# A change to a kernel

A Trainium2 kernel in raw Bass. Each change is traced through the code before it is run; then its result is given, and at the end why.

## The inputs

From the reference program:

~~~python
kernel_name = 'mk_gps_d2_gnn_r16_015d8a'
~~~

The reference program's inputs, by name, type and shape:

~~~text
x: float32 [6250, 256]
src: int32 [100000]
dst: int32 [100000]
edge_weight: float32 [100000]
L0_gnn_W1: float32 [256, 512]
L0_gnn_b1: float32 [512]
L0_gnn_W2: float32 [512, 256]
L0_gnn_b2: float32 [256]
L0_mix_Wq: float32 [256, 256]
L0_mix_Wk: float32 [256, 256]
L0_mix_Wv: float32 [256, 256]
L0_mix_Wm: float32 [256, 256]
L0_mix_W1: float32 [512, 512]
L0_mix_W2: float32 [512, 256]
L0_mix_g1: float32 [256]
L0_mix_b1: float32 [256]
L0_mix_g2: float32 [256]
L0_mix_b2: float32 [256]
L0_ffn_router_w: float32 [32, 256]
L0_ffn_router_b: float32 [32]
L0_ffn_W1: float32 [32, 256, 64]
L0_ffn_b1: float32 [32, 64]
L0_ffn_W2: float32 [32, 64, 256]
L0_ffn_b2: float32 [32, 256]
L1_gnn_weight: float32 [256, 256]
L1_mix_Wq: float32 [4, 256, 256]
L1_mix_Wk: float32 [4, 256, 256]
L1_mix_Wv: float32 [4, 256, 256]
L1_mix_Wo: float32 [4, 256, 256]
L1_mix_bo: float32 [4, 256]
L1_mix_ln1_g: float32 [4, 256]
L1_mix_ln1_b: float32 [4, 256]
L1_mix_W1: float32 [4, 256, 1024]
L1_mix_b1: float32 [4, 1024]
L1_mix_W2: float32 [4, 1024, 256]
L1_mix_b2: float32 [4, 256]
L1_mix_ln2_g: float32 [4, 256]
L1_mix_ln2_b: float32 [4, 256]
L1_ffn_router_w1: float32 [256, 128]
L1_ffn_router_b1: float32 [128]
L1_ffn_router_w2: float32 [128, 6]
L1_ffn_router_b2: float32 [6]
L1_ffn_expert_w1: float32 [6, 256, 256]
L1_ffn_expert_b1: float32 [6, 256]
L1_ffn_expert_w2: float32 [6, 256, 256]
L1_ffn_expert_b2: float32 [6, 256]
L1_ffn_expert_w3: float32 [6, 256, 256]
L1_ffn_expert_b3: float32 [6, 256]
~~~

## The kernel

This version passes the check below. Parts that the changes do not touch are left out, as marked.

~~~python
from contextlib import ExitStack
import concourse.bass as bass
from concourse import mybir
from concourse.alu_op_type import AluOpType as ALU
F32 = mybir.dt.float32
BF16 = mybir.dt.bfloat16
I32 = mybir.dt.int32
U32 = mybir.dt.uint32
ACT = mybir.ActivationFunctionType
AX = mybir.AxisListType
N, D, E = 6250, 256, 100000
T = 125
NT = N // T
# ... lines 14 to 20 stand in the diff
HEADS, DH = 8, 32
LAYERS = 4
# ... lines 23 to 26 left out
SCALE = DH ** -0.25
LOWEST = -3.0e38
# ... lines 29 to 36 stand in the diff
    return [">" + x for x in names]
KINDS = {
# ... lines 39 to 81 left out
class Stages:
    def __init__(self, sem, engine):
        self.sem, self.base, self.names, self.ahead = sem, {}, {}, {}
        self.phase, self.next, self.begun = None, 0, 0
        at = 0
# ... lines 87 to 93 left out
    def done(self, phase, stage, i, s=1):
        names, early = self.names[phase], self.ahead[phase]
        if stage in early:
            if first(i):
                return self.sem, self.base[phase] + 2 * early.index(stage) + s + 1
            i = i - 1
        at = self.base[phase] + 2 * len(early) + 2 * names.index(stage) + s + 1
        return self.sem, i * (2 * len(names)) + at
    def add(self, phase, stage, slots, s=None):
# ... lines 103 to 106 left out
        if self.begun < 2 * len(early):
            assert early[self.begun // 2] == stage, stage
            self.begun += n
            return self.sem, n
# ... lines 111 to 121 left out
        return self.sem, n + skipped
    def all(self, phase):
        return self.sem, self.base[phase]
class Transfers:
    def __init__(self, sems, phases):
        self.sems, self.phases = sems, phases
    def done(self, phase, i, s):
        before = self.phases.index(phase) * (NP - s)
        return self.sems[s], 16 * i + 16 * (before + 1)
# ... lines 131 to 153 left out
def pairs_ahead(engine, load, store):
# ... lines 155 to 157 left out
    with engine.Fori(1, NP - 2) as i:
# ... lines 159 to 163 left out
def first(i):
    return isinstance(i, int) and i == 0
def build(nc, a, out):
    ctx = ExitStack()
    with ctx:
        def sb(name, shape, dt=F32):
            return ctx.enter_context(nc.sbuf_tensor("sb_" + name, shape, dt))
        def sem(name):
            return ctx.enter_context(nc.semaphore(name))
        def dram(name, shape, dt=F32):
            return nc.dram_tensor("scratch_" + name, shape, dt).ap()
# ... lines 175 to 181 stand in the diff
        agg_all = sb("AGG", [128, NT * (D + 1)])
        XM = xm_all[0:T, :].rearrange("p (t n) -> p t n", n=D)
        AGG = agg_all[0:T, :].rearrange("p (t n) -> p t n", n=D + 1)
        work = {n: sb("work_" + n, [128, 2, 512]) for n in ("XC", "ZT", "QT", "KT", "TM", "FT", "QF")}
        VT = sb("VT", [T, 2, 2, 2, 129])
        HT = sb("HT", [128, 2, 8, CH])
        W0 = sb("W0", [128, 2048])
        W1 = sb("W1", [128, 4096])
        rows = sb("rows", [128, RING, D + 1])
# ... lines 191 to 204 stand in the diff
        MM = sb("MM", [128, 2, D])
        rowA, rowB = sb("rowA", [T, D]), sb("rowB", [T, D])
        rowR, rowS = sb("rowR", [T, NEXP]), sb("rowS", [T, NEXP1])
        STAT, MV = sb("STAT", [T, 2, 2, 6]), sb("MV", [T, 2, 2, 2])
        RV, RY, RT = (sb(n, [T, 2, 2]) for n in ("RV", "RY", "RT"))
        DN = sb("DN", [T, 2, 16])
        KM = sb("KM", [128, 2, 2])
        NM, NEG, AL, RUN = (sb(n, [128, 2]) for n in ("NM", "NEG", "AL", "RUN"))
        LG, OH = sb("LG", [T, 2, 2, NEXP]), sb("OH", [T, 2, 2, NEXP])
        MX, IXF = sb("MX", [T, 2, 2, 8]), sb("IXF", [T, 2, 2, 8])
        IX = sb("IX", [T, 2, 2, 8], U32)
        LM, GD, GA, GB = (sb(n, [T, 2, 2]) for n in ("LM", "GD", "GA", "GB"))
        DG, DY, DT = (sb(n, [T, NT]) for n in ("DG", "DY", "DT"))
        zero = sb("zero", [T, 1])
        grT, gendT = sb("grT", [NT, 1]), sb("gendT", [NT, 1])
# ... lines 220 to 223 left out
        col_at, at = {}, 0
        for name, source in vectors.items():
# ... lines 226 to 230 left out
        cols = sb("cols", [128, at])
# ... lines 232 to 247 left out
        bank = [ctx.enter_context(nc.psum_tensor(f"bank{n}", [128, 512], F32)) for n in range(8)]
        PA, PB, PC = ([bank[3 * s + n] for s in range(2)] for n in range(3))
        PSUMS = bank[6:8]
# ... lines 251 to 254 left out
        def part(region, at, k, n):
            return region[:, at:at + k * n].rearrange("p (k n) -> p k n", k=k)
# ... lines 257 to 259 left out
        w0_gnn1, w0_gnn2 = part(W0, 0, 2, 512), part(W0, 1024, 4, D)
        w1_gnn = part(W0, 0, 2, D)
        w0_m, w0_mix1, w0_mix2 = part(W1, 0, 2, D), part(W1, 512, 4, 512), part(W1, 2560, 4, D)
        w1_up, w1_down = part(W1, 0, 2, 1024), part(W1, 2048, 8, D)
        w0_up, w0_down = part(agg_all, 0, 2, NEXP * HEXP), part(agg_all, 4096, 16, D)
# ... lines 265 to 269 left out
        bexp0 = W1[0:NEXP, 2048:2048 + D]
        bexp1 = W1[0:NEXP1, 0:D]
        GT = W1[0:8, 256:256 + 2 * CH].rearrange("p (s n) -> p s n", s=2)
        P8, G1, G2 = (W1[0:T, at:at + 32].rearrange("p (s t e) -> p s t e", s=2, t=2) for at in (768, 800, 832))
        vector_rows, router_rows = HT[0:n_cols, 1, 0, 0:128], HT[0:NEXP, 1, 2:4, 0:128]
        w0_router = sb("w0_router", [128, 2, NEXP])
        w1_exp = [[part(W1, 1024 + 512 * (2 * m + e), 2, D) if e < 2 else part(agg_all, 512 * (NEXP1 * m + e), 2, D)
# ... lines 277 to 292 stand in the diff
        def transfers(name, phases):
            return Transfers([sem(f"{name}_{s}") for s in range(2)], phases)
# ... lines 295 to 304 left out
        weights_loaded = {p: sem("weights_" + p.replace(".", "_")) for p in PHASES}
        weights_loaded["rest"] = sem("weights_rest")
        weight_loads = {}
        consts_loaded = sem("consts_loaded")
        consts_made = sem("consts_made")
        consts_turned = sem("consts_turned")
        edges_loaded = sem("edges_loaded")
        blanked = sem("blanked")
        context_step = sem("context_step")
        sort_step = sem("sort_step")
# ... lines 315 to 322 stand in the diff
        onehot_made = sem("onehot_made")
        group_added = sem("group_added")
        agg_zeroed = sem("agg_zeroed")
        degree_step = sem("degree_step")
        def wait(engine, mark):
            engine.wait_ge(*mark)
        def hold(engine):
            engine.nop(nofuse=True)
# ... lines 331 to 337 left out
                        wait(engine, mark)
        CONTEXTS = ["A0"] + [f"A1.{n}" for n in range(LAYERS)]
# ... lines 340 to 350 stand in the diff
            def load(phase, *moves):
                for dst, source in moves:
                    sp.dma_start(dst, source).then_inc(weights_loaded[phase], 16)
# ... lines 354 to 363 stand in the diff
                if len(v.shape) == 2:
                    v = v.rearrange("l n -> (l n)")
# ... lines 366 to 372 left out
            def load_a0(i, slots):
                for s in slots:
                    if not first(i):
                        wait(sp, dve_done.done("A0", "z", i - 1, s))
                    sp.dma_start(XC[s], tiles(a["x"])[:, bass.ds(4 * i + 2 * s, 2), :])\
# ... lines 378 to 397 left out
            def load_b0(i, slots):
                for s in slots:
                    if not first(i):
                        wait(sp, pe_done.done("B0", "qT", i - 1, s))
                    sp.dma_start(QT[s], tiles(q0_d)[:, bass.ds(4 * i + 2 * s, 2), :])\
                        .then_inc(q_loaded.sems[s], 16)
                for s in slots:
                    if not first(i):
                        wait(sp, pe_done.done("B0", "h1", i - 1, s))
                    sp.dma_start(FT[s], xT_d[bass.ds(2 * i + s, 1), :, :].rearrange("u p (k n) -> p (u k) n", k=2))\
                        .then_inc(f_loaded.sems[s], 16)
                for s in slots:
                    if not first(i):
                        wait(sp, dve_done.done("B0", "r", i - 1, s))
                    sp.dma_start(ZT[s], tiles(xn0_d)[:, bass.ds(4 * i + 2 * s, 2), :])\
                        .then_inc(z_loaded.sems[s], 16)
                    sp.dma_start(XC[s], tiles(a["x"])[:, bass.ds(4 * i + 2 * s, 2), :])\
                        .then_inc(x_loaded.sems[s], 16)
            def store_b0(i, slots):
                for s in slots:
                    wait(sp, dve_done.done("B0", "r", i, s))
# ... lines 419 to 430 stand in the diff
            def load_c0a(i, slots):
                for s in slots:
                    if not first(i):
                        wait(sp, dve_done.done("C0a", "h", i - 1, s))
                    sp.dma_start(ZT[s], tiles(xn0_d)[:, bass.ds(4 * i + 2 * s, 2), :])\
                        .then_inc(z_loaded.sems[s], 16)
                for s in slots:
                    if not first(i):
                        wait(sp, dve_done.done("C0a", "x1", i - 1, s))
                    sp.dma_start(XC[s], tiles(r_d)[:, bass.ds(4 * i + 2 * s, 2), :])\
# ... lines 441 to 447 left out
            sp.dma_start(pos1_again, pos1_d).then_inc(unspilled, 16)
            sp.dma_start(rec1_again, rec1_d).then_inc(unspilled, 16)
# ... lines 450 to 517 left out
        def _(pool):
# ... lines 519 to 533 left out
            made(nc.gpsimd.memset(srec[:], 0.0))
            pool.wait_ge(consts_made, 8)
            made(nc.gpsimd.memset(srec[:, :, 1:2], -1.0))
            pool.wait_ge(consts_made, 9)
            for e in range(2):
                pool.dma_start(sorted_d[e].rearrange("(p t) c -> p t c", p=128), srec[:]).then_inc(blanked, 16)
            made(nc.gpsimd.iota(iota_t[:], pattern=[[1, T]], base=0, channel_multiplier=0,
                                allow_small_or_imprecise_dtypes=True))
            made(nc.gpsimd.iota(iota32[:], pattern=[[1, NEXP]], base=0, channel_multiplier=0,
# ... lines 543 to 546 left out
            pool.wait_ge(consts_made, 14)
            for h in range(4):
# ... lines 549 to 604 stand in the diff
                wait(pool, mark)
            gather(0, xn0_d)
# ... lines 607 to 618 left out
        def _(act):
            def move(dst, source, func=ACT.Copy, **k):
                return nc.scalar.activation(dst, source, func, **k)
            act.wait_ge(consts_turned, 1)
            move(cols[:], PC[0][:, 0:n_cols]).then_inc(consts_turned, 1)
# ... lines 624 to 681 left out
            def copy_turned(i, slots):
                for s in slots:
# ... lines 684 to 686 left out
                    move(QF[s], pfeat(PSUMS[s])).then_inc(*act_done.add("C0b", "zT", slots, s))
# ... lines 688 to 767 left out
            def body_c1b(i, slots):
# ... lines 769 to 775 left out
                def layer(e, m):
                    P, name = (PB, PC)[m], "ab"[m]
# ... lines 778 to 800 left out
        def _(dve):
# ... lines 802 to 811 left out
            def norm(phase, i, slots, source, pre="", ready=None):
# ... lines 813 to 822 left out
                for s in slots:
                    self_wait(phase, pre + "stats", i, s)
                    for t in range(2):
                        if t == 0:
                            hold(dve)
# ... lines 828 to 836 left out
            def normed(s, dst, x, t):
                return nc.vector.tensor_scalar(dst[:, t, :], x[:, t, :], MV[:, s, t, 0:1], RY[:, s, t:t + 1],
# ... lines 839 to 847 stand in the diff
                count = [count]
                def step(ins):
                    ins.then_inc(sort_step, 1)
                    count[0] += 1
                    dve.wait_ge(sort_step, count[0])
                return step
            def sort_prepare(e):
                key, other = ((src_i, dst_i), (dst_i, src_i))[e]
# ... lines 856 to 866 stand in the diff
                else:
# ... lines 868 to 897 stand in the diff
                step(nc.vector.tensor_tensor_scan(gend, gr, tmp[:, 0:NT], 0.0, ALU.add, ALU.add))
                step(nc.vector.tensor_tensor(base, gend, gr, ALU.subtract))
# ... lines 900 to 940 stand in the diff
            def begin_a0(i, slots):
                norm("A0", i, slots, lambda s: XC[s], ready=lambda s: wait(dve, x_loaded.done("A0", i, s)))
# ... lines 943 to 947 left out
                    normed(s, ZT[s], XC[s], 1).then_inc(*dve_done.add("A0", "z", slots, s))
# ... lines 949 to 955 stand in the diff
                        .then_inc(*dve_done.add("A0", "kmin", slots, s))
# ... lines 957 to 962 left out
                for name, x, P in (("k", KT, PB), ("q", QT, PA)):
                    for s in slots:
                        wait(dve, act_done.done("A0", name + "exp", i, s))
                        nc.vector.scalar_tensor_tensor(x[s], ptok(P[s]), 0.0, x[s], ALU.max, ALU.add)\
                            .then_inc(*dve_done.add("A0", name, slots, s))
                for s in slots:
# ... lines 969 to 971 left out
                    elif not first(i):
# ... lines 973 to 979 stand in the diff
                if phase == "A0":
                    for k in range(2):
                        ins = nc.vector.tensor_scalar(KD[:, k, :], ident[:], CTX[:, k, 128:129], None, ALU.mult)
                    ins.then_inc(context_step, 1)
                    for k in range(2):
                        ins = nc.vector.scalar_tensor_tensor(CN[:, k, :], CTX[:, k, 0:128], float(N), blocks[:],
                                                             ALU.mult, ALU.mult)
                else:
                    nc.vector.reciprocal(KR[:], CTX[:, :, 128:129]).then_inc(context_step, 1)
                    wait(dve, context(phase, "scaled"))
                    for k in range(2):
                        ins = nc.vector.scalar_tensor_tensor(CN[:, k, :], CTX[:, k, 0:128], KR[:, k, :], blocks[:],
                                                             ALU.mult, ALU.mult)
                ins.then_inc(context_step, 1)
                wait(dve, context(phase, "ready"))
                nc.vector.memset(RUN[:], LOWEST)
# ... lines 996 to 1001 stand in the diff
            nc.vector.tensor_tensor(rowB[:], rowB[:], rowC, ALU.add).then_inc(degree_step, 1)
            dve.wait_ge(degree_step, 1)
            def begin_b0(i, slots):
                for s in slots:
# ... lines 1006 to 1008 left out
                    nc.vector.tensor_tensor(TM[s], QT[s], both(KSB), ALU.mult)\
# ... lines 1010 to 1021 left out
                for s in slots:
                    self_wait("B0", "denrec", i, s)
                    nc.vector.tensor_tensor(heads(QT[s]), heads(QT[s]), per_head(s), ALU.mult)\
                        .then_inc(*dve_done.add("B0", "q", slots, s))
            def body_b0(i, slots, after):
                norm("B0", i, slots, lambda s: ptok(PB[s]), ready=lambda s: wait(dve, pe_done.done("B0", "msg", i, s)))
                for s in slots:
                    normed(s, TM[s], ptok(PB[s]), 0)
# ... lines 1030 to 1036 stand in the diff
                    if not first(i):
                        wait(dve, k_stored.done("B0", i - 1, s))
                    nc.vector.tensor_tensor(KT[s], ZT[s], XC[s], ALU.add)\
                        .then_inc(*dve_done.add("B0", "ox", slots, s))
                for s in slots:
# ... lines 1042 to 1048 stand in the diff
                    normed(s, TM[s], ptok(PA[s]), 0)
                    normed(s, TM[s], ptok(PA[s]), 1).then_inc(*dve_done.add("B0", "oz", slots, s))
                for s in slots:
                    self_wait("B0", "oz", i, s)
                    nc.vector.tensor_tensor(TM[s], TM[s], both(rowA[:]), ALU.mult)\
                        .then_inc(*dve_done.add("B0", "og", slots, s))
                for s in slots:
                    self_wait("B0", "og", i, s)
# ... lines 1057 to 1064 stand in the diff
            def one_hots(e, turn, u0, u1):
                for u in range(u0, u1):
                    dve.wait_ge(row_free, turn * RING + (e * NS + u + 1))
                    at = turn * RING + u
                    nc.vector.tensor_scalar(onehot[:, u, :], iota_t[:],
                                            srec[:, bass.ds(at, 1), 1:2].rearrange("p t u -> p (t u)"),
                                            srec[:, bass.ds(at, 1), 2:3].rearrange("p t u -> p (t u)"),
                                            ALU.is_equal, ALU.mult).then_inc(onehot_made, 1)
            def add_groups(e, turn, g0, g1):
                for g in range(g0, g1):
                    b = dve.value_load(gblk[0:1, e, bass.ds(turn * GROUPS + g, 1)], min_val=0, max_val=NT - 1)
                    dve.wait_ge(row_free, turn * RING + (e * NS + RING + 2 * g + 2))
                    dve.wait_ge(group_added, turn * GROUPS + (e * NG + 2 + g))
                    sums = AGG[:, bass.ds(b, 1), :]
                    nc.vector.tensor_tensor(sums, sums, PSUMS[g % 2][0:T, 0:D + 1].rearrange("p (u n) -> p u n", u=1),
# ... lines 1080 to 1088 left out
            def sum_edges(e):
# ... lines 1090 to 1096 left out
                dve.wait_ge(group_added, (e + 1) * NG + 2)
# ... lines 1098 to 1186 left out
            for n in range(LAYERS):
# ... lines 1188 to 1194 left out
                def body_a1(i, slots, after, phase=f"A1.{n}", begin=begin_a1):
# ... lines 1196 to 1240 left out
                    for k in range(2):
                        ins = nc.vector.scalar_tensor_tensor(CTX[:, k, :], CTX[:, k, :], AL[:, k:k + 1],
                                                             PC[0][:, 256 * k:256 * k + 129], ALU.mult, ALU.add)
# ... lines 1244 to 1249 left out
                pairs_next(dve, begin_a1, body_a1)
                self_wait(f"A1.{n}", "ctx", NP - 1)
# ... lines 1252 to 1259 stand in the diff
                        wait(dve, pe_done.done(phase, "att", i, s))
                        nc.vector.tensor_tensor(state(i, s), state(i, s), ptok(PB[s]), ALU.add)\
# ... lines 1262 to 1266 left out
                    norm(phase, i, slots, lambda s: state(i, s),
                         ready=lambda s: (self_wait(phase, "bo", i, s), hold(dve)))
# ... lines 1269 to 1273 left out
                def body_b1(i, slots, after, phase=f"B1.{n}", begin=begin_b1):
                    if phase == "B1.0":
                        n_tiles = 2 * len(slots)
                        nc.vector.tensor_copy(AGG[:, bass.ds(4 * i, n_tiles), :],
                                              zero[:].rearrange("p (t n) -> p t n", t=1)
                                              .to_broadcast([T, n_tiles, D + 1])).then_inc(agg_zeroed, 1)
# ... lines 1280 to 1296 left out
            dve.wait_ge(group_added, 2 * NG + 2)
            enter(dve, "C1a")
            count = [1]
            def mark(k, ins):
                ins.then_inc(degree_step, 1)
                count[0] += 1
                dve.wait_ge(degree_step, count[0])
# ... lines 1304 to 1396 left out
        def _(pe):
# ... lines 1398 to 1403 left out
            def tokens(dst, source, w, k0=0, k1=2, begin=True, end=True):
                for k in range(k0, k1):
                    for t in range(2):
                        ins = nc.tensor.matmul(dst[:, t, :], source[:, k, T * t:T * t + T], w[:, k, :],
# ... lines 1408 to 1410 left out
            def hidden(dst, w, b0, sources):
                for b in range(2):
                    n = 0
                    for source, k0 in sources:
                        for k in range(2):
                            ins = nc.tensor.matmul(dst[:, b, :], w[:, k0 + k, 128 * (b0 + b):128 * (b0 + b) + 128],
                                                   source[:, k, :], start=(n == 0), stop=(n == 2 * len(sources) - 1))
# ... lines 1418 to 1433 stand in the diff
                for u in range(2 * g0, 2 * g1):
                    pe.wait_ge(gathered[u], turn * 16 + (16 * (e * NS // RING + 1)))
                    pe.wait_ge(onehot_made, turn * RING + (e * NS + u + 1))
                    if u % 2 == 0:
                        pe.wait_ge(group_added, turn * GROUPS + (e * NG + u // 2 + 1))
                    nc.tensor.matmul(PSUMS[u // 2 % 2][0:T, 0:D + 1], onehot[:, u, :], rows[:, u, :],
                                     start=(u % 2 == 0), stop=(u % 2 == 1)).then_inc(row_free, 1)
# ... lines 1441 to 1444 left out
            def sum_edges(e):
                with pe.Fori(0, NS // RING) as i:
# ... lines 1447 to 1537 left out
            def body_c0a(i, slots):
# ... lines 1539 to 1543 left out
                for h, P in enumerate((PB, PC)):
                    for s in slots:
# ... lines 1546 to 1549 left out
                        hidden(pfeat(P[s]), w0_gnn1, 2 * h, ((FT[s], 0),)).then_inc(*pe_done.add("C0a", f"h{h}", slots, s))
# ... lines 1551 to 1555 left out
            def turn_z(i, slots):
                for s in slots:
# ... lines 1558 to 1560 left out
                    turn_tok(pfeat(PSUMS[s]), ZB[s]).then_inc(*pe_done.add("C0b", "zT", slots, s))
# ... lines 1562 to 1582 left out
            def body_c0b(i, slots, after):
                def up(p):
                    for s in slots:
# ... lines 1586 to 1592 left out
                        P = pfeat((PB, PC)[p % 2][s])
# ... lines 1594 to 1800 left out
~~~

## The check

Each version is built for the chip and then run in the instruction-level simulator with its race detector on. The run must end, and the outputs must be finite and agree with the reference within bounds. A version can fail by a data race, a semaphore race, a deadlock, NaN or inf, wrong values, a read of memory that it has not written, or a refusal by the build. The simulator fills memory that was never written with NaN and refuses most reads of bytes that still belong to an earlier tile.

## Change 1, to the kernel above

~~~diff
--- before.py
+++ after.py
@@ -14,7 +14,11 @@
 CH = 2 * T
 NC = N // CH
 NP = (NC + 1) // 2
-EC = E // T
+P = 128
+EM = E // P
+EC = EM + 1
+LAST = E - P * EM
+FIRST_COLUMNS = 96
 GR = 256
 NG = (E + NT * (GR - 1)) // GR
 NS = 2 * NG
@@ -29,8 +33,10 @@
 ROUND = 12582912.0
 GUESS = 0x5F3759DF
 MASKED = 1e30
+SECOND = 1024.0
+PADDING = 1 << 24
 RING = 8
-assert T * EC == E and NC % 2 == 1 and NS % (2 * RING) == 0 and EC % (2 * RING) == 0
+assert 0 < LAST <= P and NC % 2 == 1 and NS % RING == 0
 RSQRT = ["var", "bits", "half", "guess"] + [f"newton{n}{x}" for n in range(3) for x in "abc"]
 LN = ["stats", "mean"] + RSQRT
 def ahead(*names):
@@ -175,7 +181,7 @@
         xn0_d, r_d, x2_d, xn1_d, q0_d = (dram(n, [N, D]) for n in ("xn0", "r", "x2", "xn1", "q0"))
         xT_d, qT_d = (dram(n, [NC, 128, 2 * CH]) for n in ("xT", "qT"))
         sorted_d = [dram(f"sorted{e}", [128 * NS, 3]) for e in range(2)]
-        rec1_d, pos1_d = dram("rec1", [T, EC * 3]), dram("pos1", [T, EC], U32)
+        rec1_d, pos1_d = dram("rec1", [P, EC * 3]), dram("pos1", [P, EC], U32)
         def tiles(x):
             return x.rearrange("(t p) n -> p t n", p=T)
         xm_all = sb("XM", [128, NT * D])
@@ -191,14 +197,12 @@
         onehot = work["TM"][:, :, :].rearrange("p s n -> p (s n)")[:, 0:RING * T].rearrange("p (u n) -> p u n", n=T)
         srec = sb("srec", [128, NS, 3])
         gblk = sb("gblk", [1, 2, NG], I32)
-        ring_idx = sb("ring_idx", [128, 2, RING], U32)
-        ring_rec = sb("ring_rec", [T, 2, RING * 3])
         ident = sb("ident", [128, 128])
         ones = sb("ones", [128, 128])
         lower = sb("lower", [128, 128])
         blocks = sb("blocks", [128, 128])
         iota_t = sb("iota_t", [128, T])
-        iota_b = sb("iota_b", [T, NT])
+        iota_b = sb("iota_b", [P, NT])
         iota32 = sb("iota32", [T, NEXP])
         CTX = sb("CTX", [128, 2, 129])
         KR = sb("KR", [128, 2, 1])
@@ -277,16 +281,18 @@
                    for e in range(NEXP1)] for m in range(3)]
         w1_rh, w1_router = part(W0, 512, 2, 128), part(W0, 768, 1, NEXP1)
         def xs(n, w=1):
-            return xm_all[0:T, n * EC:(n + w) * EC]
+            return xm_all[:, n * EC:(n + w) * EC]
         src_i, dst_i, ew = xs(0).bitcast(I32), xs(1).bitcast(I32), xs(2)
         pos = [xs(3).bitcast(U32), xs(7).bitcast(U32)]
         rec = [xs(4, 3), xs(8, 3)]
-        keyf, blk, is_b, scan, rank, start, lane, tmp = (agg_all[0:T, n * EC:(n + 1) * EC] for n in range(8))
+        keyf, blk, is_b, scan, rank, start, lane, tmp = (agg_all[:, n * EC:(n + 1) * EC] for n in range(8))
+        half, odd, step_of = keyf, lane, start
         iota_g = agg_all[0:NT, 8 * EC:8 * EC + NG]
         gcmp = agg_all[0:NT, 8 * EC + NG:8 * EC + 2 * NG]
-        tot, gr, gend, base = (agg_all[0:T, n:n + NT] for n in range(8 * EC + 2 * NG, 8 * EC + 2 * NG + 4 * NT, NT))
-        pos1_again = agg_all[0:T, 8192:8192 + EC].bitcast(U32)
-        rec1_again = agg_all[0:T, 8192 + EC:8192 + 4 * EC]
+        tot, gr, gend, base, packed = (agg_all[:, n:n + NT]
+                                       for n in range(8 * EC + 2 * NG, 8 * EC + 2 * NG + 5 * NT, NT))
+        pos1_again = agg_all[:, 8192:8192 + EC].bitcast(U32)
+        rec1_again = agg_all[:, 8192 + EC:8192 + 4 * EC]
         pe_done = Stages(sem("psum_filled"), "pe")
         act_done = Stages(sem("act_stage_done"), "act")
         dve_done = Stages(sem("dve_stage_done"), "dve")
@@ -315,8 +321,8 @@
         sort_sums = sem("sort_sums")
         spilled = sem("spilled")
         unspilled = sem("unspilled")
-        ring_copied = sem("ring_copied")
-        scattered = [sem(f"scattered_{h}") for h in range(2)]
+        edges_padded = sem("edges_padded")
+        scattered = [sem(f"scattered_{e}") for e in range(2)]
         srec_loaded = sem("srec_loaded")
         gathered = [sem(f"gathered_{q}") for q in range(RING)]
         row_free = sem("row_free")
@@ -340,11 +346,17 @@
         CONTEXT_STEPS = ["scaled", "masked", "turned", "turned_out", "times_w", "ready", "cleared"]
         def context(phase, step):
             return context_step, len(CONTEXT_STEPS) * CONTEXTS.index(phase) + CONTEXT_STEPS.index(step) + 1
-        RANKED = 8
-        COUNTED = RANKED + 4 * NT
-        GROUPED = COUNTED + 8
-        STARTED = GROUPED + 2 * NT
-        SORT_STEPS = STARTED + 9
+        PREPARED = 12
+        RANKED = PREPARED + 2 * NT
+        COUNTED = RANKED + 3
+        DECODED = COUNTED + 6
+        GROUPED = DECODED + 8
+        PLACE = 2 * NT + 6
+        CHUNKS = ((slice(0, FIRST_COLUMNS), slice(FIRST_COLUMNS, EC)), (slice(0, EC),))
+        SORT_BASE = (0, GROUPED + 2 * PLACE + 3)
+        SORT_END = SORT_BASE[1] + GROUPED + PLACE + 3
+        def placed(e, n):
+            return SORT_BASE[e] + GROUPED + PLACE * n
         block = ctx.enter_context(nc.Block())
         @block.sync
         def _(sp):
@@ -354,10 +366,13 @@
                 weight_loads[phase] = 16 * len(moves)
             def row(v):
                 return v.rearrange("(u n) -> u n", u=1).to_broadcast([T, v.shape[0]])
-            def spread(x):
-                return x.rearrange("(p c) -> p c", p=T)
-            for dst, source in ((src_i, a["src"]), (dst_i, a["dst"]), (ew, a["edge_weight"])):
-                sp.dma_start(dst, spread(source)).then_inc(edges_loaded, 16)
+            edges = ((src_i, a["src"]), (dst_i, a["dst"]), (ew, a["edge_weight"]))
+            for dst, source in edges:
+                sp.dma_start(dst[:, 0:EM], source[0:P * EM].rearrange("(p c) -> p c", p=P)).then_inc(edges_loaded, 16)
+            sp.wait_ge(edges_padded, 3)
+            for dst, source in edges:
+                sp.dma_start(dst[0:LAST, EM:EC], source[P * EM:E].rearrange("(p c) -> p c", c=1))\
+                    .then_inc(edges_loaded, 16)
             load("A0", (wk, byk(a["L0_mix_Wk"])), (wv, byk(a["L0_mix_Wv"])), (wq, byk(a["L0_mix_Wq"])))
             for name, source in vectors.items():
                 v = a[source]
@@ -419,12 +434,11 @@
                     sp.dma_start(tiles(r_d)[:, bass.ds(4 * i + 2 * s, 2), :], KT[s])\
                         .then_inc(k_stored.sems[s], 16)
             pairs_ahead(sp, load_b0, store_b0)
-            wait(sp, (sort_step, 2 * SORT_STEPS))
+            sp.wait_ge(sort_step, placed(1, 1))
             sp.dma_start(rec1_d, rec[1]).then_inc(spilled, 16)
             sp.dma_start(pos1_d, pos[1]).then_inc(spilled, 16)
             def load_sorted(e):
-                for h in range(2):
-                    wait(sp, (scattered[h], (e + 1) * 16 * EC // 2))
+                sp.wait_ge(scattered[e], 16 * EC)
                 sp.dma_start(srec[:], sorted_d[e].rearrange("(p t) c -> p t c", p=128)).then_inc(srec_loaded, 16)
             load_sorted(0)
             enter(sp, "C0a")
@@ -549,56 +563,30 @@
                 made(nc.gpsimd.memset(blocks[32 * h:32 * h + 32, 32 * h:32 * h + 32], 1.0))
             pool.wait_ge(consts_made, 18)
             nc.gpsimd.memset(rows[:, :, D:D + 1], 1.0).then_inc(row_free, RING)
-            copies = [0]
             def scatter(e):
                 pool.wait_ge(blanked, 32)
-                if e == 0:
-                    pool.wait_ge(sort_step, SORT_STEPS)
-                    p_all, r_all = pos[0], rec[0]
-                else:
+                if e:
                     pool.wait_ge(unspilled, 32)
-                    p_all, r_all = pos1_again, rec1_again
-                c0 = copies[0]
-                def both_halves(i):
-                    for h in range(2):
-                        at = i * (2 * RING) + h * RING
-                        if e or not first(i):
-                            pool.wait_ge(scattered[h], i * (16 * RING) + e * 16 * EC // 2)
-                        nc.gpsimd.tensor_copy(ring_idx[0:T, h, :], p_all[:, bass.ds(at, RING)])\
-                            .then_inc(ring_copied, 1)
-                        nc.gpsimd.tensor_copy(ring_rec[:, h, :], r_all[:, bass.ds(3 * at, 3 * RING)])\
-                            .then_inc(ring_copied, 1)
-                        settled(i * 4 + (c0 + 2 * h + 2))
-                        for q in range(RING):
-                            nc.gpsimd.indirect_dma_start(
-                                out=sorted_d[e], out_offset=bass.IndirectOffsetOnAxis(
-                                    ap=ring_idx[0:T, h, q:q + 1], axis=0),
-                                in_=ring_rec[:, h, 3 * q:3 * q + 3], in_offset=None).then_inc(scattered[h], 16)
-                both_halves(0)
-                with pool.Fori(1, EC // (2 * RING)) as i:
-                    both_halves(i)
-                copies[0] += 4 * (EC // (2 * RING))
-            def settled(count):
-                pool.wait_ge(ring_copied, count)
-                hold(pool)
+                p_all, r_all = (pos[0], rec[0]) if e == 0 else (pos1_again, rec1_again)
+                for c in range(EC):
+                    for n, chunk in enumerate(CHUNKS[0]):
+                        if e == 0 and c == chunk.start:
+                            pool.wait_ge(sort_step, placed(0, n + 1))
+                            hold(pool)
+                    n = P if c < EM else LAST
+                    nc.gpsimd.indirect_dma_start(
+                        out=sorted_d[e], out_offset=bass.IndirectOffsetOnAxis(ap=p_all[0:n, c:c + 1], axis=0),
+                        in_=r_all[0:n, 3 * c:3 * c + 3], in_offset=None).then_inc(scattered[e], 16)
             def gather(e, table):
                 pool.wait_ge(srec_loaded, 16 * (e + 1))
-                c0 = copies[0]
-                with pool.Fori(0, NS // (2 * RING)) as i:
-                    for h in range(2):
-                        at = i * (2 * RING) + h * RING
-                        nc.gpsimd.tensor_copy(ring_idx[:, h, :],
-                                              srec[:, bass.ds(at, RING), 0:1].bitcast(U32)
-                                              .rearrange("p t u -> p (t u)")).then_inc(ring_copied, 1)
-                        settled(i * 2 + (c0 + h + 1))
-                        for q in range(RING):
-                            pool.wait_ge(row_free, at + (e * NS + q + 1))
-                            hold(pool)
-                            nc.gpsimd.indirect_dma_start(
-                                out=rows[:, q, 0:D], out_offset=None, in_=table,
-                                in_offset=bass.IndirectOffsetOnAxis(ap=ring_idx[:, h, q:q + 1], axis=0))\
-                                .then_inc(gathered[q], 16)
-                copies[0] += 2 * (NS // (2 * RING))
+                hold(pool)
+                for t in range(NS):
+                    pool.wait_ge(row_free, e * NS + t + 1)
+                    hold(pool)
+                    nc.gpsimd.indirect_dma_start(
+                        out=rows[:, t % RING, 0:D], out_offset=None, in_=table,
+                        in_offset=bass.IndirectOffsetOnAxis(
+                            ap=srec[:, t, 0:1].bitcast(U32), axis=0)).then_inc(gathered[t % RING], 16)
             scatter(0)
             wait_all = z_stored.all("B0")
             for mark in wait_all:
@@ -839,9 +827,11 @@
                                                ALU.subtract, ALU.mult)
             def state(i, s):
                 return XM[:, bass.ds(4 * i + 2 * s, 2), :]
-            dve.wait_ge(edges_loaded, 48)
+            for x, pad in ((src_i, PADDING), (dst_i, PADDING), (ew, 0.0)):
+                nc.vector.memset(x[:, EM:EC], pad).then_inc(edges_padded, 1)
+            dve.wait_ge(edges_loaded, 96)
             sums_at, sums_of_groups = PSUMS
-            TOT, BEFORE, TOTT = sums_at[0:T, 0:NT], sums_at[0:T, 64:64 + NT], sums_at[0:NT, 128:129]
+            TOT, BEFORE, TOTT = sums_at[:, 0:NT], sums_at[:, 64:64 + NT], sums_at[0:NT, 128:129]
             GENDT, TILE_OF = sums_of_groups[0:NT, 0:1], sums_of_groups[0:1, 8:8 + NG]
             to_groups = (1.0 / GR, (GR - 1) / (2.0 * GR))
             def steps(count):
@@ -856,11 +846,15 @@
                 fields = rec[e].rearrange("p (c f) -> p c f", f=3)
                 def field(n):
                     return fields[:, :, n:n + 1].rearrange("p c u -> p (c u)")
-                step = steps(e * SORT_STEPS)
+                step = steps(SORT_BASE[e])
                 step(nc.vector.tensor_copy(keyf, key))
                 step(nc.vector.tensor_scalar(blk, keyf, float((T - 1) / 2), 1.0 / T, ALU.subtract, ALU.mult))
                 step(nc.vector.tensor_scalar(blk, blk, ROUND, ROUND, ALU.add, ALU.subtract))
                 step(nc.vector.scalar_tensor_tensor(field(1), blk, float(-T), keyf, ALU.mult, ALU.add))
+                step(nc.vector.tensor_scalar(half, blk, 0.5, 0.5, ALU.subtract, ALU.mult))
+                step(nc.vector.tensor_scalar(half, half, ROUND, ROUND, ALU.add, ALU.subtract))
+                step(nc.vector.scalar_tensor_tensor(odd, half, -2.0, blk, ALU.mult, ALU.add))
+                step(nc.vector.tensor_scalar(step_of, odd, SECOND - 1.0, 1.0, ALU.mult, ALU.add))
                 step(nc.vector.tensor_copy(field(0).bitcast(I32), other))
                 if e == 0:
                     step(nc.vector.tensor_copy(field(2), ew))
@@ -868,30 +862,36 @@
                     step(nc.vector.memset(field(2), 1.0))
                 step(nc.vector.memset(rank, 0.0))
                 step(nc.vector.memset(tmp, 0.0))
-            is_b2, scan2 = lane, start
             def sort_rank(e, k):
-                before = e * SORT_STEPS + RANKED
-                def compare(buffer, j, over):
-                    dve.wait_ge(sort_step, k * 8 + (before - over))
-                    nc.vector.tensor_scalar(buffer, blk, iota_b[:, bass.ds(2 * k + j, 1)], None, ALU.is_equal)\
-                        .then_inc(sort_step, 1)
-                def place(buffer, found, j, over):
-                    nc.vector.tensor_copy(tot[:, bass.ds(2 * k + j, 1)], found[:, EC - 1:EC]).then_inc(sort_step, 1)
-                    dve.wait_ge(sort_step, k * 8 + (before + over))
-                    hold(dve)
-                    nc.vector.copy_predicated(rank, buffer.bitcast(I32), found).then_inc(sort_step, 1)
-                compare(is_b, 0, 2)
-                compare(is_b2, 1, 0)
-                for j, (buffer, found) in enumerate(((is_b, scan), (is_b2, scan2))):
-                    dve.wait_ge(sort_step, k * 8 + (before + j + 1))
-                    nc.vector.tensor_tensor_scan(found, buffer, tmp, 0.0, ALU.add, ALU.add).then_inc(sort_step, 1)
-                dve.wait_ge(sort_step, k * 8 + (before + 3))
-                place(is_b, scan, 0, 3)
-                dve.wait_ge(sort_step, k * 8 + (before + 4))
-                place(is_b2, scan2, 1, 6)
+                before = SORT_BASE[e] + PREPARED
+                dve.wait_ge(sort_step, k * 4 + before)
+                nc.vector.scalar_tensor_tensor(is_b, half, iota_b[:, bass.ds(k, 1)], step_of, ALU.is_equal, ALU.mult)\
+                    .then_inc(sort_step, 1)
+                dve.wait_ge(sort_step, k * 4 + (before + 1))
+                nc.vector.tensor_tensor_scan(scan, is_b, tmp, 0.0, ALU.add, ALU.add).then_inc(sort_step, 1)
+                dve.wait_ge(sort_step, k * 4 + (before + 2))
+                nc.vector.tensor_copy(packed[:, bass.ds(k, 1)], scan[:, EC - 1:EC]).then_inc(sort_step, 1)
+                hold(dve)
+                nc.vector.copy_predicated(rank, is_b.bitcast(I32), scan).then_inc(sort_step, 1)
+            def sort_decode(e):
+                dve.wait_ge(sort_step, SORT_BASE[e] + RANKED)
+                step = steps(SORT_BASE[e] + RANKED)
+                pairs_of = tot.rearrange("p (k u) -> p k u", u=2)
+                first_of, second_of = (pairs_of[:, :, u:u + 1].rearrange("p k u -> p (k u)") for u in range(2))
+                both_of = packed[:, 0:NT // 2]
+                high = (SECOND / 2 - 0.5, 1.0 / SECOND)
+                step(nc.vector.tensor_scalar(second_of, both_of, *high, ALU.subtract, ALU.mult))
+                step(nc.vector.tensor_scalar(second_of, second_of, ROUND, ROUND, ALU.add, ALU.subtract))
+                step(nc.vector.scalar_tensor_tensor(first_of, second_of, -SECOND, both_of, ALU.mult, ALU.add))
+                step(nc.vector.tensor_scalar(is_b, rank, *high, ALU.subtract, ALU.mult))
+                step(nc.vector.tensor_scalar(is_b, is_b, ROUND, ROUND, ALU.add, ALU.subtract))
+                step(nc.vector.scalar_tensor_tensor(rank, is_b, -SECOND, rank, ALU.mult, ALU.add))
+                step(nc.vector.tensor_tensor(is_b, is_b, rank, ALU.subtract))
+                step(nc.vector.tensor_tensor(is_b, is_b, odd, ALU.mult))
+                step(nc.vector.tensor_tensor(rank, rank, is_b, ALU.add))
             def sort_groups(e):
                 dve.wait_ge(sort_sums, 3 * e + 1)
-                step = steps(e * SORT_STEPS + COUNTED)
+                step = steps(SORT_BASE[e] + DECODED)
                 step(nc.vector.memset(start, 0.0))
                 step(nc.vector.tensor_scalar(gr, TOT, *to_groups, ALU.mult, ALU.add))
                 step(nc.vector.tensor_scalar(gr, gr, ROUND, ROUND, ALU.add, ALU.subtract))
@@ -900,41 +900,53 @@
                 step(nc.vector.scalar_tensor_tensor(base, base, float(GR), BEFORE, ALU.mult, ALU.add))
                 step(nc.vector.tensor_scalar(grT[:], TOTT, *to_groups, ALU.mult, ALU.add))
                 step(nc.vector.tensor_scalar(grT[:], grT[:], ROUND, ROUND, ALU.add, ALU.subtract))
-            def sort_start(e, k):
-                before = e * SORT_STEPS + GROUPED
+            is_b2 = lane
+            def sort_start(e, n, k):
+                cols, before = CHUNKS[e][n], placed(e, n)
                 for j, buffer in enumerate((is_b, is_b2)):
                     dve.wait_ge(sort_step, k * 4 + (before + j - 1))
-                    nc.vector.tensor_scalar(buffer, blk, iota_b[:, bass.ds(2 * k + j, 1)],
+                    nc.vector.tensor_scalar(buffer[:, cols], blk[:, cols], iota_b[:, bass.ds(2 * k + j, 1)],
                                             base[:, bass.ds(2 * k + j, 1)], ALU.is_equal, ALU.mult)\
                         .then_inc(sort_step, 1)
                 for j, buffer in enumerate((is_b, is_b2)):
                     dve.wait_ge(sort_step, k * 4 + (before + 2 * j + 1))
-                    nc.vector.tensor_tensor(start, start, buffer, ALU.add).then_inc(sort_step, 1)
-            def sort_finish(e):
-                dve.wait_ge(sort_step, e * SORT_STEPS + STARTED)
-                step = steps(e * SORT_STEPS + STARTED)
-                step(nc.vector.scalar_tensor_tensor(start, start, -1.0, rank, ALU.add, ALU.add))
-                step(nc.vector.tensor_scalar(lane, start, 63.5, 1.0 / 128, ALU.subtract, ALU.mult))
-                step(nc.vector.tensor_scalar(lane, lane, ROUND, ROUND, ALU.add, ALU.subtract))
-                step(nc.vector.scalar_tensor_tensor(start, lane, -128.0, start, ALU.mult, ALU.add))
-                step(nc.vector.scalar_tensor_tensor(start, start, float(NS), lane, ALU.mult, ALU.add))
-                step(nc.vector.tensor_copy(pos[e], start))
+                    nc.vector.tensor_tensor(start[:, cols], start[:, cols], buffer[:, cols], ALU.add)\
+                        .then_inc(sort_step, 1)
+            def sort_place(e, n):
+                begun = placed(e, n) + 2 * NT
+                dve.wait_ge(sort_step, begun)
+                step = steps(begun)
+                at, of, slot = (x[:, CHUNKS[e][n]] for x in (start, rank, lane))
+                step(nc.vector.scalar_tensor_tensor(at, at, -1.0, of, ALU.add, ALU.add))
+                step(nc.vector.tensor_scalar(slot, at, 63.5, 1.0 / 128, ALU.subtract, ALU.mult))
+                step(nc.vector.tensor_scalar(slot, slot, ROUND, ROUND, ALU.add, ALU.subtract))
+                step(nc.vector.scalar_tensor_tensor(at, slot, -128.0, at, ALU.mult, ALU.add))
+                step(nc.vector.scalar_tensor_tensor(at, at, float(NS), slot, ALU.mult, ALU.add))
+                step(nc.vector.tensor_copy(pos[e][:, CHUNKS[e][n]], at))
+            def sort_blocks(e):
+                step = steps(placed(e, len(CHUNKS[e])))
                 dve.wait_ge(sort_sums, 3 * e + 2)
                 step(nc.vector.tensor_tensor(gendT[:], GENDT, grT[:], ALU.add))
                 step(nc.vector.tensor_scalar(gcmp, iota_g, gendT[:], None, ALU.is_ge))
                 dve.wait_ge(sort_sums, 3 * e + 3)
                 step(nc.vector.tensor_scalar(gblk[:, e, :], TILE_OF, float(NT - 1), None, ALU.min))
-            def sort_beside(part, i, half):
-                if not (isinstance(i, int) and 4 * i + 2 * half >= NT):
-                    part(1, i * 2 + half)
+            def rank_beside(i, h):
+                if not (isinstance(i, int) and 4 * i + 2 * h >= NT):
+                    sort_rank(1, i * 2 + h)
+            def start_beside(i, h):
+                if not (isinstance(i, int) and 4 * i + 2 * h >= NT):
+                    sort_start(1, 0, i * 2 + h)
             dve.wait_ge(consts_made, 7)
             sort_prepare(0)
             with dve.Fori(0, NT // 2) as k:
                 sort_rank(0, k)
+            sort_decode(0)
             sort_groups(0)
-            with dve.Fori(0, NT // 2) as k:
-                sort_start(0, k)
-            sort_finish(0)
+            for n in range(len(CHUNKS[0])):
+                with dve.Fori(0, NT // 2) as k:
+                    sort_start(0, n, k)
+                sort_place(0, n)
+            sort_blocks(0)
             sort_prepare(1)
             dve.wait_ge(consts_loaded, 16 * (len(vectors) + 3))
             dve.wait_ge(consts_made, 18)
@@ -949,7 +961,7 @@
             def body_a0(i, slots, after):
                 if after:
                     begin_a0(i + 1, after)
-                sort_beside(sort_rank, i, 0)
+                rank_beside(i, 0)
                 for s in slots:
                     wait(dve, pe_done.done("A0", "k", i, s))
                     nc.vector.tensor_scalar(KT[s], ptok(PB[s]), 0.0, None, ALU.min)\
@@ -973,7 +985,7 @@
                         self_wait("A0", "ctx", i - 1, 1)
                     nc.vector.tensor_tensor(CTX[:], CTX[:], PB[s][:, :].rearrange("p (k n) -> p k n", k=2)[:, :, 0:129],
                                             ALU.add).then_inc(*dve_done.add("A0", "ctx", slots, s))
-                sort_beside(sort_rank, i, 1)
+                rank_beside(i, 1)
             pairs_next(dve, begin_a0, body_a0)
             self_wait("A0", "ctx", NP - 1)
             def make_context(phase):
@@ -996,6 +1008,7 @@
                 nc.vector.memset(CTX[:], 0.0).then_inc(context_step, 1)
                 wait(dve, context(phase, "cleared"))
             make_context("A0")
+            sort_decode(1)
             sort_groups(1)
             enter(dve, "B0")
             dve.wait_ge(weights_loaded["B0"], weight_loads["B0"])
@@ -1030,7 +1043,7 @@
                     normed(s, TM[s], ptok(PB[s]), 1).then_inc(*dve_done.add("B0", "m", slots, s))
                 if after:
                     begin_b0(i + 1, after)
-                sort_beside(sort_start, i, 0)
+                start_beside(i, 0)
                 for s in slots:
                     wait(dve, z_loaded.done("B0", i, s))
                     wait(dve, x_loaded.done("B0", i, s))
@@ -1042,7 +1055,7 @@
                     self_wait("B0", "ox", i, s)
                     nc.vector.tensor_tensor(KT[s], KT[s], both(rowB[:]), ALU.add)\
                         .then_inc(*dve_done.add("B0", "or", slots, s))
-                sort_beside(sort_start, i, 1)
+                start_beside(i, 1)
                 norm("B0", i, slots, lambda s: ptok(PA[s]), "o",
                      ready=lambda s: wait(dve, pe_done.done("B0", "out", i, s)))
                 for s in slots:
@@ -1057,8 +1070,9 @@
                     nc.vector.tensor_tensor(KT[s], KT[s], TM[s], ALU.add)\
                         .then_inc(*dve_done.add("B0", "r", slots, s))
             pairs_next(dve, begin_b0, body_b0)
-            sort_finish(1)
-            dve.wait_ge(sort_step, 2 * SORT_STEPS)
+            sort_place(1, 0)
+            sort_blocks(1)
+            dve.wait_ge(sort_step, SORT_END)
             nc.vector.memset(zero[:], 0.0)
             nc.vector.memset(agg_all[0:T, :], 0.0).then_inc(agg_zeroed, 1)
             dve.wait_ge(agg_zeroed, 1)
@@ -1252,8 +1266,7 @@
                 make_context(f"A1.{n}")
                 enter(dve, f"B1.{n}")
                 if n == 0:
-                    for h in range(2):
-                        dve.wait_ge(scattered[h], 16 * EC)
+                    dve.wait_ge(scattered[1], 16 * EC)
                 dve.wait_ge(weights_loaded[f"B1.{n}"], weight_loads[f"B1.{n}"])
                 def begin_b1(i, slots, phase=f"B1.{n}"):
                     for s in slots:
@@ -1418,16 +1431,16 @@
                             n += 1
                 return ins
             def sort_counts(e):
-                pe.wait_ge(sort_step, e * SORT_STEPS + COUNTED)
-                nc.tensor.matmul(PSUMS[0][0:T, 0:NT], ones[0:T, 0:T], tot, start=True, stop=True)
-                nc.tensor.matmul(PSUMS[0][0:T, 64:64 + NT], lower[0:T, 0:T], tot, start=True, stop=True)
-                nc.tensor.matmul(PSUMS[0][0:NT, 128:129], tot, ones[0:T, 0:1], start=True, stop=True)\
+                pe.wait_ge(sort_step, SORT_BASE[e] + COUNTED)
+                nc.tensor.matmul(PSUMS[0][:, 0:NT], ones[:], tot, start=True, stop=True)
+                nc.tensor.matmul(PSUMS[0][:, 64:64 + NT], lower[:], tot, start=True, stop=True)
+                nc.tensor.matmul(PSUMS[0][0:NT, 128:129], tot, ones[:, 0:1], start=True, stop=True)\
                     .then_inc(sort_sums, 1)
-                pe.wait_ge(sort_step, e * SORT_STEPS + GROUPED)
+                pe.wait_ge(sort_step, SORT_BASE[e] + GROUPED)
                 nc.tensor.matmul(PSUMS[1][0:NT, 0:1], lower[0:NT, 0:NT], grT[:], start=True, stop=True)\
                     .then_inc(sort_sums, 1)
             def sort_tiles(e):
-                pe.wait_ge(sort_step, (e + 1) * SORT_STEPS - 1)
+                pe.wait_ge(sort_step, placed(e, len(CHUNKS[e])) + 2)
                 nc.tensor.matmul(PSUMS[1][0:1, 8:8 + NG], ones[0:NT, 0:1], gcmp, start=True, stop=True)\
                     .then_inc(sort_sums, 1)
             def sum_groups(e, turn, g0, g1):
~~~

### Trace

1. Hunks in order.
- Constants: P=128, EM=781, EC=782, LAST=100000-99968=32, FIRST_COLUMNS=96. NG=112750//256=440 and NS=880.
- `rec1_d`, `pos1_d` get P rows.
- `ring_idx`, `ring_rec` go, and `iota_b` gets 128 rows.
- The `xs` and `agg_all` sort views get 128 rows, with the aliases `half`, `odd`, `step_of` and the new `packed`.
- Semaphores: `ring_copied` goes, `edges_padded` comes, and `scattered` is indexed by sort.
- Sort step constants are rebuilt with `CHUNKS` and `placed`.
- sp: six edge loads, a new spill wait and a new scattered wait.
- pool: scatter and gather are unrolled and read offsets directly.
- DVE: pad memsets, packed ranking, `sort_decode`, chunked start and place, `sort_blocks`.
- PE: 128-row count matmuls and new waits.

2. Do the views fit and stay apart? `xm_all` has 12800 columns and 11*782=8602. In `agg_all` 8*782=6256, plus 880 is 7136, plus 5*50 is 7386, below 8192. `rec1_again` ends at 8192+3128=11320, below 12850. They fit. SBUF use falls.

3. Edge loads. The first three write columns 0..780. `nc.vector.memset(x[:, EM:EC], pad)` writes only column 781. sp passes `sp.wait_ge(edges_padded, 3)` before writing rows 0..31 of that column, so memset and load are ordered. Six loads give 96, and DVE waits 96, the full total. The shapes are [128,781] against 99968 elements and [32,1] against 32. Rows 32..127 of column 781 keep the pad, so nothing is read unwritten. The memsets stand before DVE's edge wait, so sp and DVE do not wait on each other there.

4. Step counts. `sort_prepare`: copy, two blk, field1, two half, odd, step_of, field0, field2, two memsets: 12 = PREPARED. Rank: 25 trips of 4 = 100 = 2*NT, so RANKED=112. Decode has 9 steps: COUNTED=115 after three, DECODED=121. Groups has 8, GROUPED=129. Place: 25*4+6=106=PLACE. Blocks: 3. Sort 0 ends at 129+212+3=344=SORT_BASE[1]; SORT_END=344+129+106+3=582. All agree.

5. Do aliases lose live data? `half` overwrites `keyf` after field(1) has read it. `odd` is `lane` and `step_of` is `start`. `start` is cleared in `sort_groups`, after ranking has finished with `step_of`. `odd` is last read in decode step 8, before `is_b2 = lane` is written in `sort_start`. Each `step` waits for its own increment, which is the semaphore the Trainium skill asks for between dependent VectorE instructions. Closed.

6. Ranking, k=0: the wait at 12, STT to 13, wait 13, scan to 14, wait 14, copy of the last column to 15, predicated copy to 16. k=1 waits 4+12=16, so `is_b`, `scan` and `rank` are free. k=24 waits 108 and ends at 112. The copy and the predicated copy share only reads of `scan`. In A0, i=12, h=1 gives 4*12+2=50, skipped; k covers 0..24.

7. Is the packing exact? A partition holds at most 782 of one block, under 1024; the largest packed sum is about 782*1024, under 2^24. Decode: (first+1024*second-511.5)/1024 has a fraction between -0.4995 and 0.265 around `second`, so rounding gives `second`. Value 0 gives 0. `rank = first + odd*(second-first)` picks the right count. `first_of` and `second_of` cover all 50 columns of `tot`. The half formula: blk=2m gives m-0.25, blk=2m+1 gives m+0.25; both round to m.

8. Padding: key 16777216 gives blk 134217, half 67108, which matches no k under 25, and no iota_b value under 50. Its place starts at -1, slot -1, at 127, then 127*880-1=111759: finite and non-negative. It is never scattered, since `n = P if c < EM else LAST` takes 32 rows in column 781.

9. Chunked start. n=0 uses columns 0:96, n=1 96:782; `start` was zeroed whole and `blk`, `base`, `rank` are untouched by `sort_place` outside its columns except that `start` and `lane` are used in the same chunk. For k=0 of n=1 the first wait is placed(0,1)-1, and `step` has already waited for placed(0,1). Within trip k, add j=0 waits 4k+before+1, add j=1 waits 4k+before+3, so both buffers and `start` are ready. The next `is_b` write waits 4k+before+3 of the old trip, after its reader. Closed.

10. PE. `tot` is written on 128 partitions by decode's third step, and PE waits COUNTED=115. TOT at 0:50, BEFORE at 64:114, TOTT at 128: one bank, no accumulation continuing across them, so cleared bits do no harm (the Trainium skill's PSUM page says `first_mm` clears bits, not data). DVE waits `sort_sums`. `sort_tiles` waits placed+2, after gcmp. The writers of `ones`, `lower` and `iota_b` on rows 125..127 are left out; they are declared with 128 rows, but their fills are not printed.

11. Could `sort_decode(1)` after `make_context("A0")` block PE? If PE ran `sort_counts(1)` before its own context steps, both would wait. PE's call order is left out, so no finding rests on it.

12. Scatter. c=0 waits placed(0,1), after pos[0][:, 0:96] is written; c=96 waits placed(0,2). `rec[0]` is older. 782 DMAs raise `scattered[e]` to 12512, and the waits use 16*EC=12512, the full total, so no partial count is read. `blanked` 32 orders the blank writes. The destination indices are distinct per edge. For e=1 sp spills at placed(1,1), after `sort_place(1,0)`; the reload and `unspilled` 32 follow. The many DMAs now in flight have no SBUF staging to overwrite.

13. Gather. Offsets are now read from `srec` by DMA. t=8 waits row_free 9, meaning one matmul beyond the initial 8, which frees slot 0; t=879 waits 880. e=1, t=0 waits 881: 873 matmuls, so u=872, slot 0, is done. Each `gathered[q]` rises 16 per turn, which matches PE's wait `turn * 16 + 16`. Is `srec` reloaded while gather(0) still reads it? `load_sorted(1)` needs all of `scattered[1]`; scatter(1) needs `pos1_again`, which lies over AGG columns that the edge sums of sort 0 fill. Those sums consume every gathered row. The sp wait before the reload is left out, but that overlap needs such a wait in the base kernel.

14. Does the module name `P` break a function? The printed `P` loop variables are local to nested functions; sp's and scatter's uses see the module constant. `cols` in `sort_start` is local too.

15. Weighing. No printed line gives a fault. Riskiest is the direct DMA read of indices: `pool.wait_ge(sort_step, placed(0, n + 1))` closes it for scatter(0), `pool.wait_ge(unspilled, 32)` for scatter(1) and `pool.wait_ge(srec_loaded, 16 * (e + 1))` for gather. The remaining doubt lies in unprinted PE order and constant fills. A pass is forecast.

Verdict before the run: it passes the check (chance of passing: 79 in 100).

### Result

The version passed the check. It also gave the right result on a Trainium2 chip.

## Why change 1 passed

A near version produced NaN or inf:

~~~text
NonfiniteError: sb_XM has 96 nan elements, 0.0319693094629156%
~~~

From that version to this one:

~~~diff
--- before.py
+++ after.py
@@ -35,4 +35,5 @@
 MASKED = 1e30
 SECOND = 1024.0
+PADDING = 1 << 24
 RING = 8
 assert 0 < LAST <= P and NC % 2 == 1 and NS % RING == 0
@@ -827,5 +828,5 @@
             def state(i, s):
                 return XM[:, bass.ds(4 * i + 2 * s, 2), :]
-            for x, pad in ((src_i, -1), (dst_i, -1), (ew, 0.0)):
+            for x, pad in ((src_i, PADDING), (dst_i, PADDING), (ew, 0.0)):
                 nc.vector.memset(x[:, EM:EC], pad).then_inc(edges_padded, 1)
             dve.wait_ge(edges_loaded, 96)
~~~

The risky place is the padding in rows 32..127 of column 781. Scatter skips it (`n = P if c < EM else LAST`), but another reader does not: `sp.dma_start(rec1_d, rec[1])` copies all of `rec[1]` as F32. Before that, `sort_prepare(1)` runs `nc.vector.tensor_copy(field(0).bitcast(I32), other)`, with `other` being `src_i`, so the integer pad lands bit for bit in field 0.

In the near version the pad -1 has the bit pattern 0xFFFFFFFF, a float NaN. The message's numbers fit: 128-32 = 96 elements, and 96 of 128*2346 = 300288 is 0.03197 per cent, where 2346 = 3*782 is the width of `rec[1]`. The message names only `sb_XM`, so the spill is the likely reader. `PADDING = 1 << 24` is 0x01000000, which reads as 2^-125, finite.

It still sorts nowhere: 16777216 is exact in fp32, blk is 134217 and half 67108, so it matches no block and gets rank 0 and position 111759.

The deciding rule comes from the message together with the code: a finite integer may be a NaN when its bytes are read as F32.

The trace in hindsight. The forecast was right. Steps 3 and 8 carried the padding: rows 32..127 are written, match no block and are never scattered. Step 8 tested the pad only as a number; it did not follow `other` into field 0 or notice that the spill reads every row of `rec[1]` as F32, which is where the near version most likely failed. Steps 10, 11 and 13 left open the constant fills, PE's call order and the sp wait before the `pos1_again` reload, all on left-out lines; the pass settles them for the simulated run, and the chip result was also right.

To carry over. When integer padding is added to memory that is later copied or read through a float view, check the pad's bit pattern as a float as well as its value, and follow it into every whole-tile read, not only the reads that use it.
